# Step offsets of the softmax-sum range check and of the input-row prefetch in a hand-scheduled two-layer graph-attention kernel

A Trainium2 kernel in Tile, reviewed for correctness before it was run.

## The reference

~~~python
import numpy as np
import jax
import jax.numpy as jnp
def _softmax(x, axis=-1):
    return jax.nn.softmax(x, axis=axis)
def _gelu(x):
    return jax.nn.gelu(x, approximate=True)
def _silu(x):
    return jax.nn.silu(x)
def _sigmoid(x):
    return jax.nn.sigmoid(x)
def _layernorm(x, axis=-1, eps=1e-5):
    m = jnp.mean(x, axis=axis, keepdims=True)
    v = jnp.var(x, axis=axis, keepdims=True)
    return (x - m) / jnp.sqrt(v + eps)
def _scatter_add(tgt, idx, src, axis=0):
    return tgt.at[idx].add(src)
def _segment_sum(src, seg, n):
    return jax.ops.segment_sum(src, seg, n)
kernel_name = 'mk_adj_preln_d2_adj_256_1b63d0'
def setup_inputs(seed: int = 0):
    np.random.seed(seed)
    _w = jnp.asarray
    def _rec_inputs():
        import jax
        import jax.numpy as jnp
        _gk = jax.random.key(seed)
        x = -0.000929 + 1 * jax.random.normal(jax.random.fold_in(_gk, 1), (16, 1024, 256), jnp.float32)
        _w = (1.0 + jnp.arange(1024, dtype=jnp.float32)) ** -0.5
        _w = _w / _w.mean()
        _pij = jnp.clip(0.03125 * _w[:, None] * _w[None, :], 0.0, 1.0)
        _a = jax.random.uniform(jax.random.fold_in(_gk, 2), (16, 1024, 1024)) < _pij
        adj = _a.astype(jnp.int32)
        return x, adj
    x, adj = _rec_inputs()
    def _L0_gnn_setup():
        import jax, jax.numpy as jnp
        import numpy as np
        B, N, E, H = (2, 2048, 256, 4)
        DK = E // H
        key = jax.random.key(seed)
        ks = jax.random.split(key, 7)
        xav = lambda k, shape, fan_in, fan_out: jax.random.uniform(k, shape, minval=-1.0, maxval=1.0, dtype=jnp.float32) * np.sqrt(6.0 / (fan_in + fan_out))
        return {'node_embeddings': jax.random.normal(ks[0], (B, N, E), dtype=jnp.float32), 'adjacency_matrices': jax.random.randint(ks[1], (B, N, N), 0, 2, dtype=jnp.int32), 'Wq': xav(ks[2], (H, E, DK), E, DK), 'Wk': xav(ks[3], (H, E, DK), E, DK), 'Wv': xav(ks[4], (H, E, DK), E, DK), 'Wo': xav(ks[5], (E, E), E, E), 'bo': jnp.zeros((E,), dtype=jnp.float32)}
    _L0_gnn_all = _L0_gnn_setup()
    _L0_gnn_in = {k: v for k, v in _L0_gnn_all.items() if k in ('Wq', 'Wk', 'Wv', 'Wo', 'bo', )}
    del _L0_gnn_all
    def _L1_gnn_setup():
        import math
        import jax, jax.numpy as jnp
        import numpy as np
        B, N, E, H = (1, 4096, 256, 8)
        D = E // H
        key = jax.random.key(seed)
        ks = jax.random.split(key, 10)
        s = 1.0 / math.sqrt(E)
        return {'x': jax.random.normal(ks[0], (B, N, E), dtype=jnp.float32), 'adjacency': jax.random.randint(ks[1], (B, N, N), 0, 2, dtype=jnp.int32), 'Wq': jax.random.normal(ks[2], (E, E), dtype=jnp.float32) * s, 'bq': jnp.zeros((E,), dtype=jnp.float32), 'Wk': jax.random.normal(ks[3], (E, E), dtype=jnp.float32) * s, 'bk': jnp.zeros((E,), dtype=jnp.float32), 'Wv': jax.random.normal(ks[4], (E, E), dtype=jnp.float32) * s, 'bv': jnp.zeros((E,), dtype=jnp.float32), 'Wo': jax.random.normal(ks[5], (E, E), dtype=jnp.float32) * s, 'bo': jnp.zeros((E,), dtype=jnp.float32)}
    _L1_gnn_all = _L1_gnn_setup()
    _L1_gnn_in = {k: v for k, v in _L1_gnn_all.items() if k in ('Wq', 'bq', 'Wk', 'bk', 'Wv', 'bv', 'Wo', 'bo', )}
    del _L1_gnn_all
    return {
        "x": x,
        "adj": adj,
        "L0_gnn_Wq": _L0_gnn_in["Wq"],
        "L0_gnn_Wk": _L0_gnn_in["Wk"],
        "L0_gnn_Wv": _L0_gnn_in["Wv"],
        "L0_gnn_Wo": _L0_gnn_in["Wo"],
        "L0_gnn_bo": _L0_gnn_in["bo"],
        "L1_gnn_Wq": _L1_gnn_in["Wq"],
        "L1_gnn_bq": _L1_gnn_in["bq"],
        "L1_gnn_Wk": _L1_gnn_in["Wk"],
        "L1_gnn_bk": _L1_gnn_in["bk"],
        "L1_gnn_Wv": _L1_gnn_in["Wv"],
        "L1_gnn_bv": _L1_gnn_in["bv"],
        "L1_gnn_Wo": _L1_gnn_in["Wo"],
        "L1_gnn_bo": _L1_gnn_in["bo"],
    }
def reference(x, adj, L0_gnn_Wq, L0_gnn_Wk, L0_gnn_Wv, L0_gnn_Wo, L0_gnn_bo, L1_gnn_Wq, L1_gnn_bq, L1_gnn_Wk, L1_gnn_bk, L1_gnn_Wv, L1_gnn_bv, L1_gnn_Wo, L1_gnn_bo):
    import jax
    import jax.numpy as jnp
    def _L0_gnn_ref(node_embeddings, adjacency_matrices, Wq, Wk, Wv, Wo, bo):
        import jax, jax.numpy as jnp
        import numpy as np
        B, N, E, H = (2, 2048, 256, 4)
        DK = E // H
        Q = jnp.einsum('bnd,hde->bhne', node_embeddings, Wq)
        K = jnp.einsum('bnd,hde->bhne', node_embeddings, Wk)
        V = jnp.einsum('bnd,hde->bhne', node_embeddings, Wv)
        scale = 1.0 / np.sqrt(DK).astype(np.float32)
        scores = jnp.einsum('bhne,bhme->bhnm', Q, K) * scale
        mask = adjacency_matrices[:, None, :, :] > 0
        scores = jnp.where(mask, scores, -jnp.inf)
        attn = jax.nn.softmax(scores, axis=-1)
        heads = jnp.einsum('bhnm,bhme->bhne', attn, V)
        concat = heads.transpose(0, 2, 1, 3).reshape(node_embeddings.shape[0], node_embeddings.shape[1], E)
        return concat @ Wo.T + bo
    def _L1_gnn_ref(x, adjacency, Wq, bq, Wk, bk, Wv, bv, Wo, bo):
        import math
        import jax, jax.numpy as jnp
        import numpy as np
        B, N, E, H = (1, 4096, 256, 8)
        D = E // H
        b, n, e = x.shape
        def heads(y):
            return y.reshape(b, n, H, D).transpose(0, 2, 1, 3)
        q = heads(x @ Wq.T + bq)
        k = heads(x @ Wk.T + bk)
        v = heads(x @ Wv.T + bv)
        scores = jnp.einsum('bhnd,bhmd->bhnm', q, k) / math.sqrt(D)
        mask = adjacency[:, None, :, :] == 0
        scores = jnp.where(mask, -jnp.inf, scores)
        w = jax.nn.softmax(scores, axis=-1)
        out = jnp.einsum('bhnm,bhmd->bhnd', w, v)
        out = out.transpose(0, 2, 1, 3).reshape(b, n, e)
        return out @ Wo.T + bo
    h = jnp.maximum(_layernorm(x, axis=-1), 0.0)
    x = x + _L0_gnn_ref(h, adj, L0_gnn_Wq, L0_gnn_Wk, L0_gnn_Wv, L0_gnn_Wo, L0_gnn_bo)
    h = jnp.maximum(_layernorm(x, axis=-1), 0.0)
    x = x + _L1_gnn_ref(h, adj, L1_gnn_Wq, L1_gnn_bq, L1_gnn_Wk, L1_gnn_bk, L1_gnn_Wv, L1_gnn_bv, L1_gnn_Wo, L1_gnn_bo)
    return x
~~~

## The kernel before

This version deadlocked:

~~~text
DeadlockException: Deadlock detected!
Tile sums_1_0_1014 (needed by I-1015, InstDMACopy from kernel.py::258) is waiting for a slot of tag 'sums0' of pool 'small' (bufs=1); all of that tag's slots are held by sums_0_0_570.
Tile adj_2_2_1088 (needed by I-1089, InstDMACopy from kernel.py::92) is waiting for a slot of tag 'adj' of pool 'adjp' (bufs=1); all of that tag's slots are held by adj_2_1_956.
Tile py_0_0_1_1_1099 (needed by I-1100, InstMatmult from kernel.py::297) is waiting for a slot of tag 'ps_s' of pool 'ps_s' (bufs=3); all of that tag's slots are held by pq_0_1_0_0_1092, ps_1_0_1_1_0_0_1075, ps_1_0_1_1_0_1_1076.
If the tiles on a line above must be live at the same time, raise bufs= for their tag or give some of them another tag.
  line 816, in kernel: with _tile.TileContext(nc) as tc:
~~~

~~~python
import math
from contextlib import ExitStack
import concourse.bass as bass
import concourse.tile as tile
from concourse import mybir
from concourse.bass import ts
from concourse.masks import make_identity
from concourse._compat import with_exitstack
F32 = mybir.dt.float32
BF16 = mybir.dt.bfloat16
I32 = mybir.dt.int32
F8 = mybir.dt.float8e4
AF = mybir.ActivationFunctionType
ALU = mybir.AluOpType
PSUM = bass.MemoryType.PSUM
P = 128
EPS = 1e-5
HEADS = (4, 8)
LEAD = 2
LARGE = ("k", "q", "values", "end_half")
COUNTS = ("count", "count_added")
SUM_MIN, SUM_MAX = 1e-15, 1e15
BIG = 1e20
MASKED = 1e30
MIN_INIT = 1e28
class Weights:
    pass
def load_weights(nc, const, a):
    w, loads = Weights(), []
    def mat(src, name):
        t = const.tile([P, 2, 256], F32, tag=name, name=name)
        loads.append((t, src.rearrange("(c p) f -> p c f", p=P)))
        return t
    def row(src, name):
        t = const.tile([P, 256], F32, tag=name, name=name)
        loads.append((t, src.partition_broadcast(P)))
        return t
    def col(src, name):
        t = const.tile([P, 2], F32, tag=name, name=name)
        loads.append((t, src.rearrange("(c p) -> p c", p=P)))
        return t
    w.k, w.q, w.v, w.o = [], [], [], []
    def mats(layer):
        for kind, of in (("k", w.k), ("q", w.q), ("v", w.v), ("o", w.o)):
            of.append(mat(a[f"w{kind}{layer}"], f"w{kind}{layer}"))
    mats(0)
    w.bo = [row(a["bo0"], "bo0"), row(a["bo1"], "bo1")]
    w.bq = col(a["bq1"], "bq1")
    w.bk = col(a["bk1"], "bk1")
    w.bv = col(a["bv1"], "bv1")
    mats(1)
    w.ident = const.tile([P, P], F32, tag="ident", name="ident")
    make_identity(nc, w.ident)
    w.ones = const.tile([P, 64], F32, tag="ones", name="ones")
    nc.gpsimd.memset(w.ones, 1.0)
    w.mhalf = const.tile([P, 4], F32, tag="mhalf", name="mhalf")
    nc.gpsimd.memset(w.mhalf, -0.5)
    return w, loads
def fast_program(ctx, tc, a, w, loads, chk):
    nc = tc.nc
    x, adj, out = a["x"], a["adj"], a["out"]
    B, N, E = x.shape
    NT = N // P
    QH = N // 512
    xp = ctx.enter_context(tc.tile_pool(name="xp", bufs=3))
    adjp = ctx.enter_context(tc.tile_pool(name="adjp", bufs=1))
    actp = ctx.enter_context(tc.tile_pool(name="actp", bufs=2))
    work = ctx.enter_context(tc.tile_pool(name="work", bufs=2))
    pp = ctx.enter_context(tc.tile_pool(name="pp", bufs=2))
    small = ctx.enter_context(tc.tile_pool(name="small", bufs=2))
    ps_s = ctx.enter_context(tc.tile_pool(name="ps_s", bufs=3, space=PSUM))
    ps_o = ctx.enter_context(tc.tile_pool(name="ps_o", bufs=1, space=PSUM))
    dram = ctx.enter_context(
        tc.tile_pool(name="dram", bufs=4, space=bass.MemoryType.DRAM)
    )
    nc.vector.memset(chk, 1.0)
    nc.scalar.activation(chk, chk, AF.Identity)
    def psum_pair(name):
        return ps_s.tile([P, 2, 512], F32, tag="ps_s", name=name)
    xs = {}
    def open_x(b, half):
        t = xp.tile([P, 4, E], F32, tag=f"x{half}", name=f"x_{b}_{half}")
        nc.sync.dma_start(t, x[b, ts(half, 512), :].rearrange("(t p) e -> p t e", p=P))
        xs[b, half] = t
    class Mask:
        def __init__(self, b):
            self.b, self.src, self.flipped, self.m = b, {}, {}, {}
        def load(self, t, at=None):
            if at is None:
                at = adjp.tile([P, N], BF16, tag="adj", name=f"adj_{self.b}_{t}")
            self.src[t] = at
            nc.gpsimd.dma_start(at, adj[self.b, ts(t, P), :])
        def flip(self, t, to=None):
            if to is None:
                to = adjp.tile([P, NT, P], BF16, tag="adjT", name=f"adjT_{self.b}_{t}")
            self.flipped[t] = to
            nc.sync.dma_start_transpose(to, self.src.pop(t))
        def put(self, t):
            qh = t // 4
            if t % 4 == 0:
                self.m[qh] = actp.tile(
                    [P, NT, 512], F8, tag="mask", bufs=5, name=f"mask_{self.b}_{qh}"
                )
            nc.scalar.activation(
                self.m[qh][:, :, ts(t % 4, P)], self.flipped.pop(t), AF.Identity,
                bias=w.mhalf[:, 0:1], saturate=False,
            )
        def second(self, u):
            m = self.m[u // 4][:, ts(u % 4, 2), :]
            nc.vector.tensor_scalar(
                m, m, -0.5, 0.5, op0=ALU.not_equal, op1=ALU.subtract, saturate=False
            )
    class Inputs:
        def __init__(self, b, layer):
            self.b, self.layer, self.n = b, layer, f"{b}_{layer}"
            self.hn, self.hT, self.mv, self.rstd, self.shift = {}, {}, {}, {}, {}
            self.qT = {}
        def stats(self, half, tiles=range(4)):
            n = f"{self.n}_{half}"
            if 0 in tiles:
                self.mv[half] = small.tile([P, 4, 2], F32, tag="mv", name=f"mv_{n}")
            mv = self.mv[half]
            for i in tiles:
                stats = small.tile(
                    [P, nc.vector.BN_STATS_DIM], F32, tag="stats", bufs=1, name=f"st_{n}_{i}"
                )
                nc.vector.bn_stats(stats, xs[self.b, half][:, i, :])
                nc.vector.bn_aggr(mv[:, i, :], stats)
            if 3 in tiles:
                ve = small.tile([P, 4], F32, bufs=1, tag="ve", name=f"ve_{n}")
                nc.vector.tensor_scalar_add(ve, mv[:, :, 1], EPS)
                self.rstd[half] = small.tile([P, 4], F32, tag="rstd", bufs=3, name=f"rstd_{n}")
                nc.gpsimd.tensor_tensor(self.rstd[half], ve, w.mhalf, ALU.pow)
                less = small.tile([P, 4], F32, bufs=1, tag="less", name=f"less_{n}")
                nc.vector.tensor_scalar_mul(less, mv[:, :, 0], -1.0)
                self.shift[half] = small.tile([P, 4], F32, tag="shift", bufs=3, name=f"shift_{n}")
                nc.gpsimd.tensor_mul(self.shift[half], less, self.rstd[half])
        def norm(self, half, tiles=range(4)):
            n = f"{self.n}_{half}"
            if 0 in tiles:
                self.hn[half] = work.tile([P, 4, E], F32, tag="hn", bufs=1, name=f"hn_{n}")
            for i in tiles:
                nc.scalar.activation(
                    self.hn[half][:, i, :], xs[self.b, half][:, i, :], AF.Relu,
                    bias=self.shift[half][:, i : i + 1], scale=self.rstd[half][:, i : i + 1],
                )
        def add_bias(self, half):
            rows = xs[self.b, half]
            nc.gpsimd.dma_start(
                rows, w.bo[self.layer].unsqueeze(1).to_broadcast([P, 4, E]), accum_op=ALU.add
            )
        def turn(self, half):
            hn = self.hn.pop(half)
            self.hT[half] = actp.tile([P, 2, 512], F32, tag="hT", name=f"hT_{self.n}_{half}")
            pt = psum_pair(f"ph_{self.n}_{half}")
            for c in range(2):
                for i in range(4):
                    nc.tensor.transpose(pt[:, c, ts(i, P)], hn[:, i, ts(c, P)], w.ident)
            nc.scalar.copy(self.hT[half], pt)
        def kq(self, half, is_q):
            if half == 0 and not is_q:
                self.kT = actp.tile([P, 2, N], F32, tag="kT", name=f"kT_{self.n}")
                self.v = actp.tile([P, NT, E], F32, tag="v", name=f"v_{self.n}")
            if is_q:
                to = self.qT[half] = actp.tile(
                    [P, 2, 512], F32, tag="qT", bufs=3, name=f"qT_{self.n}_{half}"
                )
            else:
                to = self.kT[:, :, ts(half, 512)]
            wt = w.q if is_q else w.k
            pq = psum_pair(f"pq_{self.n}_{half}_{int(is_q)}")
            for m in range(2):
                for c in range(2):
                    nc.tensor.matmul(
                        pq[:, m, :], wt[self.layer][:, c, ts(m, P)], self.hT[half][:, c, :],
                        start=(c == 0), stop=(c == 1),
                    )
            if self.layer == 0:
                if is_q:
                    nc.vector.tensor_copy(to, pq)
                else:
                    nc.scalar.copy(to, pq)
            else:
                for m in range(2):
                    if is_q:
                        nc.vector.tensor_scalar_add(to[:, m, :], pq[:, m, :], w.bq[:, m : m + 1])
                    else:
                        nc.scalar.activation(
                            to[:, m, :], pq[:, m, :], AF.Identity, bias=w.bk[:, m : m + 1]
                        )
        def test(self):
            for k in range(self.sums.shape[1] // 32):
                for bound, op in ((SUM_MIN, ALU.is_ge), (SUM_MAX, ALU.is_le)):
                    nc.vector.scalar_tensor_tensor(
                        out=chk, in0=self.sums[:, ts(k, 32)], scalar=bound, in1=chk,
                        op0=op, op1=ALU.mult,
                    )
        def k(self, half):
            self.kq(half, False)
        def q(self, half):
            self.kq(half, True)
        def values(self, half):
            pv = psum_pair(f"pv_{self.n}_{half}").rearrange("p a (t e) -> p (a t) e", e=E)
            for i in range(4):
                for c in range(2):
                    nc.tensor.matmul(
                        pv[:, i, :], self.hT[half][:, c, ts(i, P)], w.v[self.layer][:, c, :],
                        start=(c == 0), stop=(c == 1),
                    )
            nc.scalar.copy(self.v[:, ts(half, 4), :], pv)
    class Step:
        pass
    class Group:
        def __init__(self, inp, mask, qh, g, half):
            self.inp, self.mask, self.qh, self.g, self.half = inp, mask, qh, g, half
            self.layer = inp.layer
            self.D = E // HEADS[self.layer]
            self.per = P // self.D
            self.scale = 1.0 / math.sqrt(self.D)
            self.n = f"{inp.n}_{qh}_{g}"
            self.n_f = self.per * 512 // P
            self.last = qh == QH - 1 and g == 1
            self.hurry = False
            self.brief = self.last
        def steps(self):
            n_j = NT if self.layer else NT // 2
            for j in range(n_j):
                st = Step()
                st.gr, st.j, st.n, st.last = self, j, f"{self.n}_{j}", j == n_j - 1
                yield st
        def count(self, p, start, stop):
            if start:
                self.s = ps_o.tile([P, 512], F32, tag="pz", name=f"pz_{self.n}")
            for r in range(self.per):
                nc.tensor.matmul(
                    self.s[r * self.D : (r + 1) * self.D, :], w.ones[:, : self.D], p[:, r, :],
                    start=start, stop=stop,
                )
        def count_added(self):
            self.count(self.t, True, True)
        def copy_out(self):
            if self.g == 0:
                self.half.cat = work.tile([P, 2, 512], F32, tag="cat", name=f"cat_{self.n}")
            nc.scalar.copy(self.half.cat[:, self.g, :], self.o)
        def lanes(self, t):
            return t.rearrange("r (c f) -> (r c) f", f=self.n_f)
        def spread(self):
            s = work.tile([P, 512], F32, tag="s", bufs=1, name=f"s_{self.n}")
            nc.scalar.copy(s, self.s)
            sd = dram.tile([self.per, 512], F32, tag=f"sd{self.layer}", name=f"sd_{self.n}")
            nc.sync.dma_start(sd, s.rearrange("(r d) q -> r d q", d=self.D)[:, 0, :])
            inp, k = self.inp, 2 * self.qh + self.g
            if k == 0:
                inp.sums = small.tile(
                    [P, 4 * self.n_f], F32, tag=f"sums{self.layer}", bufs=1, name=f"sums_{inp.n}"
                )
            self.sn = inp.sums[:, k * self.n_f : (k + 1) * self.n_f]
            nc.sync.dma_start(self.sn, self.lanes(sd))
        def invert(self):
            vn = small.tile([P, self.n_f], F32, tag="vn", bufs=1, name=f"vn_{self.n}")
            nc.vector.reciprocal(vn, self.sn)
            vd = dram.tile([self.per, 512], F32, tag=f"vd{self.layer}", name=f"vd_{self.n}")
            nc.sync.dma_start(self.lanes(vd), vn)
            self.inv = work.tile([P, 512], F32, tag="inv", bufs=1, name=f"inv_{self.n}")
            for r in range(self.per):
                nc.sync.dma_start(
                    self.inv[r * self.D : (r + 1) * self.D, :], vd[r].partition_broadcast(self.D)
                )
        def normalize(self):
            o = self.half.cat[:, self.g, :]
            nc.gpsimd.tensor_mul(o, o, self.inv)
        def finish(self):
            inp, qh = self.inp, self.qh
            inv = work.tile([P, 512], F32, tag="inv", bufs=1, name=f"inv_{self.n}")
            py = psum_pair(f"py_{self.n}").rearrange("p a (t e) -> p (a t) e", e=E)
            rows, cat = xs[inp.b, qh], self.half.cat
            dst = out[inp.b, ts(qh, 512), :].rearrange("(t p) e -> p t e", p=P)
            for h in range(2):
                q = ts(h, 256)
                nc.vector.reciprocal(inv[:, q], self.s[:, q])
                nc.vector.tensor_mul(cat[:, self.g, q], cat[:, self.g, q], inv[:, q])
                for i in (2 * h, 2 * h + 1):
                    for c in range(2):
                        nc.tensor.matmul(
                            py[:, i, :], cat[:, c, ts(i, P)], w.o[self.layer][:, c, :],
                            start=(c == 0), stop=(c == 1),
                        )
            for h in range(2):
                t = ts(h, 2)
                nc.vector.tensor_add(rows[:, t, :], py[:, t, :], rows[:, t, :])
                nc.sync.dma_start(dst[:, t, :], rows[:, t, :])
        def end_half(self):
            inp, qh = self.inp, self.qh
            py = psum_pair(f"py_{self.n}").rearrange("p a (t e) -> p (a t) e", e=E)
            for i in range(4):
                for c in range(2):
                    nc.tensor.matmul(
                        py[:, i, :], self.half.cat[:, c, ts(i, P)], w.o[self.layer][:, c, :],
                        start=(c == 0), stop=(c == 1),
                    )
            rows = xs[inp.b, qh]
            nc.vector.tensor_add(rows, py, rows)
            if self.layer:
                nc.sync.dma_start(
                    out[inp.b, ts(qh, 512), :].rearrange("(t p) e -> p t e", p=P), rows
                )
    def scores(st):
        gr = st.gr
        D = gr.D
        st.ps = [psum_pair(f"ps_{st.n}_{i}") for i in range(2)]
        st.blocks = []
        for i in range(4):
            r, kt = (i, st.j) if gr.layer else (i % 2, 2 * st.j + i // 2)
            st.blocks.append((r, kt))
            nc.tensor.matmul(
                st.ps[i // 2][:, i % 2, :],
                gr.inp.kT[r * D : (r + 1) * D, gr.g, ts(kt, P)],
                gr.inp.qT[gr.qh][r * D : (r + 1) * D, gr.g, :],
                start=True, stop=True,
            )
    def exponentials(st, between):
        gr = st.gr
        odd = st.j % 2
        st.p = pp.tile([P, 4, 512], F32, tag=f"p{odd}", bufs=2 if odd else 7, name=f"p_{st.n}")
        for i in range(2):
            half = st.p[:, ts(i, 2), :]
            kt = st.blocks[2 * i][1]
            nc.vector.scalar_tensor_tensor(
                out=half,
                in0=gr.mask.m[gr.qh][:, kt, :].unsqueeze(1).to_broadcast([P, 2, 512]),
                scalar=BIG, in1=st.ps[i], op0=ALU.mult, op1=ALU.min,
            )
            nc.scalar.activation(half, half, AF.Exp, scale=gr.scale)
            if i == 0:
                for f in between:
                    f()
    def weigh(st):
        gr = st.gr
        D = gr.D
        if st.j == 0:
            gr.o = ps_o.tile([P, 512], F32, tag="po", name=f"po_{gr.n}")
        for i, (r, kt) in enumerate(st.blocks):
            h = gr.g * gr.per + r
            nc.tensor.matmul(
                gr.o[r * D : (r + 1) * D, :], gr.inp.v[:, kt, h * D : (h + 1) * D],
                st.p[:, i, :], start=(kt == 0), stop=(kt == NT - 1),
            )
    def add_tiles(one, two):
        a, b = one.p[:, 0:2, :], one.p[:, 2:4, :]
        nc.vector.tensor_add(a, a, b)
        engine = nc.vector if one.j else nc.gpsimd
        engine.tensor_add(b, two.p[:, 0:2, :], two.p[:, 2:4, :])
        nc.gpsimd.tensor_add(a, a, b)
        if one.j:
            nc.gpsimd.tensor_add(a, a, one.gr.t)
        one.gr.t = a
    def layer_steps(inp, mask):
        steps = []
        for qh in range(QH):
            half = Step()
            for g in range(2):
                steps += Group(inp, mask, qh, g, half).steps()
        return steps
    class Stream:
        def __init__(self, steps):
            self.steps, self.due = steps, {}
        def large(self, i):
            return any(
                f.__name__ in LARGE for f, _ in self.due.get(i, [])
            )
        def later(self, i, f, *args):
            self.due.setdefault(i, []).append((f, args))
        def rank(self, entry):
            return entry[0].__name__ in ("turn", *LARGE)
        def run(self):
            steps = self.steps
            n = len(steps)
            waiting = []
            for i in range(n + LEAD):
                now = steps[i] if i < n else None
                if i >= LEAD:
                    waiting.append(steps[i - LEAD])
                if now:
                    scores(now)
                copies = []
                if i % 2 or not self.large(i):
                    for st in waiting:
                        weigh(st)
                    for st in waiting:
                        if st.gr.layer:
                            self.count_steps(i, st)
                        if st.last:
                            copies.append(st.gr.copy_out)
                            self.end_group(i, st.gr)
                    waiting = []
                due = self.due.pop(i, [])
                for f, args in due:
                    if f.__name__ in COUNTS:
                        f(*args)
                if now:
                    exponentials(now, copies)
                else:
                    for f in copies:
                        f()
                if i % 2 and 3 <= i <= n and steps[i - 2].gr.layer == 0:
                    add_tiles(steps[i - 3], steps[i - 2])
                for f, args in sorted(due, key=self.rank):
                    if f.__name__ not in COUNTS:
                        f(*args)
            while self.due:
                for f, args in self.due.pop(min(self.due)):
                    f(*args)
        def accumulate(self, one, two):
            nc.gpsimd.dma_start(one, two, accum_op=ALU.add)
        def count_steps(self, i, st):
            gr, j = st.gr, st.j
            if gr.hurry and j >= NT - 2:
                if st.last:
                    self.counted(i, gr)
                gr.count(st.p, False, st.last)
            elif j % 2:
                one = self.steps[i - LEAD - 1].p
                if not gr.brief and j == 7:
                    self.accumulate(gr.two, gr.one)
                nc.gpsimd.tensor_add(one, one, st.p)
                if gr.hurry:
                    self.later(i + 2, gr.count, one, j == 1, False)
                elif j == 1:
                    gr.one = one
                elif j == 3:
                    self.accumulate(one, gr.one)
                    gr.one = one
                    if gr.brief:
                        self.later(i + 6, gr.count, one, True, False)
                elif gr.brief:
                    self.later(i + (4 if j == 5 else 2), gr.count, one, False, st.last)
                elif j == 5:
                    gr.two = one
                else:
                    self.later(i + 3, self.accumulate, one, gr.two)
                    self.later(i + 8, gr.count, one, True, True)
        def counted(self, i, gr):
            for entry in [e for e in self.due.get(i, []) if e[0] == gr.count]:
                self.due[i].remove(entry)
                gr.count(*entry[1])
        def end_group(self, i, gr):
            if gr.hurry:
                for f in (gr.spread, gr.finish, gr.inp.test):
                    self.later(i, f)
                return
            if gr.layer == 0:
                self.later(i + 4, gr.count_added)
                at = 4, 6, 8, 11
            else:
                at = (2, 5, 8, 11) if gr.brief else (8, 10, 13, 17)
            for k, f in zip(at, (gr.spread, gr.invert, gr.normalize)):
                self.later(i + k, f)
            if gr.last:
                self.later(i + (7 if gr.layer else 37), gr.inp.test)
            if gr.g == 1:
                self.later(i + at[3], gr.end_half)
    def open_w(n):
        for _ in range(n):
            t, src = loads.pop(0)
            nc.sync.dma_start(t, src)
    masks = [Mask(b) for b in range(B)]
    inputs = [[Inputs(b, layer) for b in range(B)] for layer in range(2)]
    mask, inp = masks[0], inputs[0][0]
    open_x(0, 0)
    stage = [pp.tile([P, 4, N], BF16, tag="p0", bufs=7, name=f"adj_0{i}") for i in range(4)]
    stage_t = pp.tile([P, 4, NT, P], BF16, tag="p1", bufs=2, name="adjT_0")
    def load(u):
        masks[u // NT].load(u % NT, stage[u // 4][:, u % 4, :])
    for u in range(4):
        load(u)
    open_w(3)
    open_x(0, 1)
    inp.stats(0)
    inp.norm(0)
    inp.stats(1)
    inp.turn(0)
    def flip(u):
        masks[u // NT].flip(u % NT, stage_t[:, u, :, :] if u < 4 else None)
    def put(u):
        masks[u // NT].put(u % NT)
    flip(0)
    flip(1)
    open_w(1)
    inp.k(0)
    inp.norm(1)
    for u in range(4, NT):
        load(u)
    inp.q(0)
    inp.turn(1)
    put(0)
    put(1)
    inp.values(0)
    flip(2)
    open_x(1, 0)
    flip(3)
    open_w(5)
    open_x(1, 1)
    inp.k(1)
    put(2)
    put(3)
    inp.q(1)
    inp.values(1)
    open_w(len(loads))
    for half in range(QH):
        inp.add_bias(half)
    def bias_of_v():
        pb = psum_pair("pb")[:, 0, :E]
        for c in range(2):
            nc.tensor.matmul(
                pb, w.bv[:, c : c + 1].to_broadcast([P, P]), w.o[1][:, c, :],
                start=(c == 0), stop=(c == 1),
            )
        nc.vector.tensor_add(w.bo[1], pb, w.bo[1])
    steps = layer_steps(inputs[0][0], masks[0])
    first, second = {0: 0}, {}
    for b in range(B):
        if b + 1 < B:
            first[b + 1] = len(steps)
            steps += layer_steps(inputs[0][b + 1], masks[b + 1])
        second[b] = len(steps)
        steps += layer_steps(inputs[1][b], masks[b])
    for st in steps[-2 * NT :]:
        st.gr.brief = True
    steps[-1].gr.hurry = True
    stream = Stream(steps)
    later = stream.later
    def norms(inp, half, *at):
        for i, f in zip(at, (inp.stats, inp.stats, inp.norm, inp.norm)):
            later(i, f, half, (0, 1) if i in (at[0], at[2]) else (2, 3))
        later(at[3] + 1, inp.add_bias, half)
    def half_inputs(inp, half, *at):
        for i, f in zip(at, (inp.turn, inp.k, inp.q, inp.values)):
            later(i, f, half)
    for u in range(4, 2 * NT):
        if u >= NT:
            later(u - 7, load, u)
        later(u - 4, flip, u)
        later(u - 3, put, u)
    later(9, bias_of_v)
    norms(inputs[0][1], 0, 0, 1, 3, 4)
    half_inputs(inputs[0][1], 0, 5, 6, 8, 10)
    norms(inputs[0][1], 1, 3, 4, 6, 7)
    half_inputs(inputs[0][1], 1, 11, 12, 14, 16)
    for b in range(B - 1):
        mine, a, c = inputs[1][b], first[b + 1], second[b]
        if b == 0:
            norms(mine, 0, a + 5, a + 6, a + 8, a + 9)
            half_inputs(mine, 0, a + 11, a + 12, a + 14, a + 14)
            norms(mine, 1, a + 13, a + 14, a + 15, c)
            half_inputs(mine, 1, c + 1, c + 3, c + 6, c + 4)
        else:
            norms(mine, 0, a - 15, a - 14, a - 12, a - 11)
            half_inputs(mine, 0, a - 9, a, a + 4, a + 6)
            norms(mine, 1, a - 11, a - 10, a - 8, a - 7)
            half_inputs(mine, 1, a - 3, a + 8, c, a + 10)
        for i, u in zip((2, 4, 6, 8, 10, 11, 12, 14), range(NT)):
            later(a + i, masks[b].second, u)
        if b + 2 < B:
            other, mask = inputs[0][b + 2], masks[b + 2]
            later(a + 1, open_x, b + 2, 0)
            later(a + 11, open_x, b + 2, 1)
            if b == 0:
                norms(other, 0, a + 14, a + 15, c + 2, c + 3)
                half_inputs(other, 0, c + 5, c + 8, c + 10, c + 14)
                norms(other, 1, c + 3, c + 4, c + 6, c + 7)
                half_inputs(other, 1, c + 9, c + 16, c + 20, c + 26)
            else:
                norms(other, 0, a + 11, a + 12, a + 13, a + 15)
                half_inputs(other, 0, c + 1, c + 6, c + 8, c + 10)
                norms(other, 1, c + 1, c + 2, c + 3, c + 5)
                half_inputs(other, 1, c + 7, c + 16, c + 20, c + 26)
            for i, t in zip((7, 12, 17, 22, 33, 37, 41, 45), range(NT)):
                later(a + i - 5 + (t > 4), mask.load, t)
                later(a + i - 2, mask.flip, t)
                later(a + i, mask.put, t)
        else:
            last, e = inputs[1][b + 1], c + 32
            norms(last, 0, c + 5, c + 6, c + 8, c + 9)
            half_inputs(last, 0, c + 11, c + 14, c + 16, c + 20)
            norms(last, 1, c + 13, c + 14, c + 16, c + 17)
            half_inputs(last, 1, c + 19, c + 24, e + 6, e + 4)
            for u in range(NT):
                later(c + 8 + 2 * u, masks[b + 1].second, u)
    stream.run()
def verdict(ctx, tc, w, chk):
    nc = tc.nc
    work = ctx.enter_context(tc.tile_pool(name="vwork", bufs=1))
    ps = ctx.enter_context(tc.tile_pool(name="vps", bufs=1, space=PSUM))
    row = work.tile([P, 1], F32, tag="row", name="row")
    nc.vector.tensor_reduce(row, chk, mybir.AxisListType.X, ALU.min)
    tot = ps.tile([1, 1], F32, tag="tot", name="tot")
    nc.tensor.matmul(tot, row, w.ones[:, 0:1], start=True, stop=True)
    bad = work.tile([1, 1], I32, tag="bad", name="bad")
    nc.vector.tensor_scalar(bad, tot, -1.0, float(P), op0=ALU.mult, op1=ALU.add)
    return bad
def careful_program(ctx, tc, a, w):
    nc = tc.nc
    x, adj, out = a["x"], a["adj"], a["out"]
    B, N, E = x.shape
    NT = N // P
    actp = ctx.enter_context(tc.tile_pool(name="cact", bufs=1))
    work = ctx.enter_context(tc.tile_pool(name="cwork", bufs=2))
    small = ctx.enter_context(tc.tile_pool(name="csmall", bufs=4))
    ps_s = ctx.enter_context(tc.tile_pool(name="cps_s", bufs=2, space=PSUM))
    ps_t = ctx.enter_context(tc.tile_pool(name="cps_t", bufs=2, space=PSUM))
    ps_o = ctx.enter_context(tc.tile_pool(name="cps_o", bufs=1, space=PSUM))
    def layer_of(b, layer, xt):
        H = HEADS[layer]
        D = E // H
        per = P // D
        scale = 1.0 / math.sqrt(D)
        hT = actp.tile([P, 2, N], F32, tag="hT", name=f"c_hT_{layer}")
        qT = actp.tile([P, 2, N], F32, tag="qT", name=f"c_qT_{layer}")
        kT = actp.tile([P, 2, N], F32, tag="kT", name=f"c_kT_{layer}")
        v = actp.tile([P, NT, E], F32, tag="v", name=f"c_v_{layer}")
        for t in range(NT):
            n = f"c_{layer}_{t}"
            stats = small.tile([P, nc.vector.BN_STATS_DIM], F32, tag="stats", name=f"st_{n}")
            nc.vector.bn_stats(stats, xt[:, t, :])
            mv = small.tile([P, 2], F32, tag="mv", name=f"mv_{n}")
            nc.vector.bn_aggr(mv, stats)
            ve = small.tile([P, 1], F32, tag="ve", name=f"ve_{n}")
            nc.vector.tensor_scalar_add(ve, mv[:, 1:2], EPS)
            rstd = small.tile([P, 1], F32, tag="rstd", name=f"rstd_{n}")
            nc.gpsimd.tensor_tensor(rstd, ve, w.mhalf[:, 0:1], ALU.pow)
            hn = work.tile([P, E], F32, tag="hn", name=f"hn_{n}")
            nc.vector.tensor_scalar(
                hn, xt[:, t, :], mv[:, 0:1], rstd, op0=ALU.subtract, op1=ALU.mult
            )
            pt = ps_t.tile([P, 2, P], F32, tag="t", name=f"pht_{n}")
            for c in range(2):
                nc.tensor.transpose(pt[:, c, :], hn[:, ts(c, P)], w.ident)
            nc.vector.tensor_scalar_max(hT[:, :, ts(t, P)], pt, 0.0)
        for t in range(NT):
            pv = ps_t.tile([P, E], F32, tag="t", name=f"c_pv_{layer}_{t}")
            for c in range(2):
                nc.tensor.matmul(
                    pv, hT[:, c, ts(t, P)], w.v[layer][:, c, :], start=(c == 0), stop=(c == 1)
                )
            nc.scalar.copy(v[:, t, :], pv)
        for half in range(N // 512):
            for m in range(2):
                for wt, dst in ((w.k[layer], kT), (w.q[layer], qT)):
                    is_q = dst is qT
                    pq = ps_t.tile(
                        [P, 512], F32, tag="t", name=f"c_pq_{layer}_{half}_{m}_{int(is_q)}"
                    )
                    for c in range(2):
                        nc.tensor.matmul(
                            pq, wt[:, c, ts(m, P)], hT[:, c, ts(half, 512)],
                            start=(c == 0), stop=(c == 1),
                        )
                    to = dst[:, m, ts(half, 512)]
                    if layer == 0:
                        nc.vector.tensor_scalar_mul(to, pq, -1.0 if is_q else 1.0)
                    elif is_q:
                        nc.vector.tensor_scalar(
                            to, pq, w.bq[:, m : m + 1], -1.0, op0=ALU.add, op1=ALU.mult
                        )
                    else:
                        nc.vector.tensor_scalar_add(to, pq, w.bk[:, m : m + 1])
        for t in range(NT):
            n = f"c_{layer}_{t}"
            ad = work.tile([P, N], I32, tag="ad", name=f"ad_{n}")
            nc.sync.dma_start(ad, adj[b, ts(t, P), :])
            mask = work.tile([P, N], F32, tag="mask", name=f"mask_{n}")
            nc.gpsimd.tensor_scalar(
                mask, ad, 0.0, MASKED,
                op0=ALU.is_le if layer == 0 else ALU.is_equal, op1=ALU.mult,
            )
            low = small.tile([P, H], F32, tag="low", name=f"low_{n}")
            tot = small.tile([P, H], F32, tag="tot", name=f"tot_{n}")
            o = ps_o.tile([P, H, D], F32, tag="o", name=f"po_{n}")
            for h in range(H):
                c, r0 = h // per, (h % per) * D
                s = ps_s.tile([P, N], F32, tag="s", name=f"ps_{n}_{h}")
                for half in range(N // 512):
                    nc.tensor.matmul(
                        s[:, ts(half, 512)], qT[r0 : r0 + D, c, ts(t, P)],
                        kT[r0 : r0 + D, c, ts(half, 512)], start=True, stop=True,
                    )
                sm = work.tile([P, N], F32, tag="sm", name=f"sm_{n}_{h}")
                nc.vector.tensor_tensor_reduce(
                    out=sm, in0=s, in1=mask, scale=scale, scalar=MIN_INIT,
                    op0=ALU.add, op1=ALU.min, accum_out=low[:, h : h + 1],
                )
                p = work.tile([P, N], F32, tag="p", name=f"p_{n}_{h}")
                nc.scalar.activation(
                    p, sm, AF.Exp, bias=low[:, h : h + 1], scale=-1.0,
                    accum_out=tot[:, h : h + 1],
                )
                for q in range(2):
                    pt = ps_t.tile([P, 4, P], F32, tag="t", name=f"ppt_{n}_{h}_{q}")
                    for k in range(4):
                        nc.tensor.transpose(pt[:, k, :], p[:, ts(4 * q + k, P)], w.ident)
                    sb = work.tile([P, 4, P], F32, tag="pT", name=f"pT_{n}_{h}_{q}")
                    nc.vector.tensor_copy(sb, pt)
                    for k in range(4):
                        kt = 4 * q + k
                        nc.tensor.matmul(
                            o[:, h, :], sb[:, k, :], v[:, kt, h * D : (h + 1) * D],
                            start=(kt == 0), stop=(kt == NT - 1),
                        )
            inv = small.tile([P, H], F32, tag="inv", name=f"inv_{n}")
            nc.vector.reciprocal(inv, tot)
            cat = work.tile([P, E], F32, tag="cat", name=f"cat_{n}")
            nc.vector.tensor_tensor(
                cat.rearrange("p (h d) -> p h d", h=H), o,
                inv.unsqueeze(2).to_broadcast([P, H, D]), ALU.mult,
            )
            pt = ps_t.tile([P, 2, P], F32, tag="t", name=f"pct_{n}")
            for c in range(2):
                nc.tensor.transpose(pt[:, c, :], cat[:, ts(c, P)], w.ident)
            catT = work.tile([P, 2, P], F32, tag="catT", name=f"catT_{n}")
            nc.vector.tensor_copy(catT, pt)
            py = ps_t.tile([P, E], F32, tag="t", name=f"py_{n}")
            for c in range(2):
                nc.tensor.matmul(
                    py, catT[:, c, :], w.o[layer][:, c, :], start=(c == 0), stop=(c == 1)
                )
            y = work.tile([P, E], F32, tag="y", name=f"y_{n}")
            nc.vector.tensor_add(y, py, w.bo[layer])
            nc.vector.tensor_add(xt[:, t, :], xt[:, t, :], y)
    with tc.For_i(0, B, 1) as b:
        xt = actp.tile([P, NT, E], F32, tag="x", name="c_x")
        nc.sync.dma_start(xt, x[b, :, :].rearrange("(t p) e -> p t e", p=P))
        for layer in range(2):
            layer_of(b, layer, xt)
        nc.sync.dma_start(out[b, :, :].rearrange("(t p) e -> p t e", p=P), xt)
@with_exitstack
def kernel_body(
    ctx: ExitStack,
    tc: tile.TileContext,
    x: bass.AP,
    adj: bass.AP,
    wq0: bass.AP,
    wk0: bass.AP,
    wv0: bass.AP,
    wo0: bass.AP,
    bo0: bass.AP,
    wq1: bass.AP,
    bq1: bass.AP,
    wk1: bass.AP,
    bk1: bass.AP,
    wv1: bass.AP,
    bv1: bass.AP,
    wo1: bass.AP,
    bo1: bass.AP,
    out: bass.AP,
):
    nc = tc.nc
    a = dict(
        x=x, adj=adj, wq0=wq0, wk0=wk0, wv0=wv0, wo0=wo0, bo0=bo0, wq1=wq1, bq1=bq1,
        wk1=wk1, bk1=bk1, wv1=wv1, bv1=bv1, wo1=wo1, bo1=bo1, out=out,
    )
    B = x.shape[0]
    const = ctx.enter_context(tc.tile_pool(name="const", bufs=1))
    w, loads = load_weights(nc, const, a)
    chk = const.tile([P, 32], F32, tag="chk", name="chk")
    with ExitStack() as fast, tc.manual_schedule():
        fast_program(fast, tc, a, w, loads, chk)
    bad = verdict(ctx, tc, w, chk)
    flag = nc.values_load(bad[0:1, 0:1], min_val=0, max_val=P)
    with tc.If(flag > 0):
        with ExitStack() as careful:
            careful_program(careful, tc, a, w)
_OUT = ((16, 1024, 256), "float32")
def kernel(**inputs):
    import numpy as _np
    import concourse.bacc as _bacc
    import concourse.tile as _tile
    from concourse import mybir as _mybir
    from concourse.bass_utils import run_bass_kernel_spmd as _run
    def given(name):
        return _np.asarray(inputs[name])
    def heads_last(w):
        return w.transpose(1, 0, 2).reshape(w.shape[1], -1)
    laid = {
        "x": given("x"),
        "adj": given("adj"),
        "wq0": heads_last(given("L0_gnn_Wq")),
        "wk0": heads_last(given("L0_gnn_Wk")),
        "wv0": heads_last(given("L0_gnn_Wv")),
        "wo0": given("L0_gnn_Wo").T,
        "bo0": given("L0_gnn_bo"),
        "wq1": given("L1_gnn_Wq").T,
        "bq1": given("L1_gnn_bq"),
        "wk1": given("L1_gnn_Wk").T,
        "bk1": given("L1_gnn_bk"),
        "wv1": given("L1_gnn_Wv").T,
        "bv1": given("L1_gnn_bv"),
        "wo1": given("L1_gnn_Wo").T,
        "bo1": given("L1_gnn_bo"),
    }
    nc = _bacc.Bacc("TRN2", target_bir_lowering=False, num_devices=1)
    arrays, args = {}, []
    for name, a in laid.items():
        a = _np.ascontiguousarray(a)
        arrays[f"in_{name}_dram"] = a
        args.append(
            nc.dram_tensor(
                f"in_{name}_dram", a.shape, _mybir.dt.from_np(a.dtype), kind="ExternalInput"
            ).ap()
        )
    shape, dtype = _OUT
    args.append(
        nc.dram_tensor(
            "out_0_dram", shape, _mybir.dt.from_np(_np.dtype(dtype)), kind="ExternalOutput"
        ).ap()
    )
    with _tile.TileContext(nc) as tc:
        kernel_body(tc, *args)
    r = _run(nc, [arrays], core_ids=[0])
    return r.results[0]["out_0_dram"]
~~~

## The change

The kernel runs two pre-norm masked attention layers over 16 batches as one hand-ordered stream of steps, with helper work queued at fixed step offsets. This version runs batch 0's layer-0 range check 7 steps after its last group ends instead of 37, so the single `sums0` buffer is free when batch 1's first sums arrive. It also loads the rows of batch b+2 two steps later, after the output store that frees the slot they reuse. Arithmetic, tile shapes and buffer counts stay as they were.

~~~diff
--- before.py
+++ after.py
@@ -455,9 +455,9 @@
                 at = (2, 5, 8, 11) if gr.brief else (8, 10, 13, 17)
             for k, f in zip(at, (gr.spread, gr.invert, gr.normalize)):
                 self.later(i + k, f)
             if gr.last:
-                self.later(i + (7 if gr.layer else 37), gr.inp.test)
+                self.later(i + (7 if gr.layer or gr.inp.b == 0 else 37), gr.inp.test)
             if gr.g == 1:
                 self.later(i + at[3], gr.end_half)
     def open_w(n):
         for _ in range(n):
@@ -561,10 +561,10 @@
         for i, u in zip((2, 4, 6, 8, 10, 11, 12, 14), range(NT)):
             later(a + i, masks[b].second, u)
         if b + 2 < B:
             other, mask = inputs[0][b + 2], masks[b + 2]
-            later(a + 1, open_x, b + 2, 0)
-            later(a + 11, open_x, b + 2, 1)
+            later(a + 3, open_x, b + 2, 0)
+            later(a + 13, open_x, b + 2, 1)
             if b == 0:
                 norms(other, 0, a + 14, a + 15, c + 2, c + 3)
                 half_inputs(other, 0, c + 5, c + 8, c + 10, c + 14)
                 norms(other, 1, c + 3, c + 4, c + 6, c + 7)
~~~

## The check

The check is the build for the chip, then a run in the instruction-level simulator with its race detector on. The run must end, and the outputs must be finite and agree with the reference within bounds. The ways it can end:

A. it passes
B. a data race: two accesses to the same memory (SBUF, PSUM or DRAM) that nothing orders, a PSUM bank conflict among them
C. a semaphore race: a wait that different increments can meet, or an increment or clear that is not ordered with a wait and can change what the wait sees
D. deadlock or hang: instructions wait on each other for ever, whether the build finds the cycle, the simulator stops, or the run times out
E. NaN or inf turns up in an output or on the way
F. wrong values: finite, but they differ from the reference by more than the check allows
G. a read of memory that was never written or still holds another tile's data, or an access out of bounds
H. the build refuses the kernel: no space, an operand or instruction that the hardware rules do not allow, or a check of the builder such as low-precision accumulation
I. the chip stops the program with an error

## The review, before the run

The order is manual, so each engine follows program order. The schedule cannot deadlock over slots if, at each tile's first write, fewer than `bufs` tiles of that tag still have a use later in the code. Layer 0 takes 16 steps per batch and layer 1 takes 32, so, for b up to 14, `first[b+1]` = 16+48b and `second[b]` = 32+48b. A group's last step has an odd index and is weighed two steps later, also odd, so the delay at even steps never moves `end_group`.

**`sums0` (bufs=1).**
- Batch 0's last layer-0 group is weighed at i=17: spread 21, invert 23, test formerly 54, now 24. Batch 1's first group is weighed at 21, and its spread writes `sums_1_0` at 25. Since 24 < 25, the reported cycle (DMA waits for test, test sits behind a reciprocal that waits for the DMA) is gone.
- All four slices of `sums_0_0` are written by step 21, so the earlier test reads nothing unwritten.
- Batch 1 still uses 37: test 33+37=70, next first write 73. The period of 48 keeps this margin; for batches 14 and 15 it is 694 against 697.

**`sums1`.** Test is at `second`+40 and the next first write at `second`+65. At the end, where the spacing is 32, it is 744 against 753.

**`x0`/`x1` (bufs=3).** `x_{b+2}` reuses the slot of `x_{b-1}`.
- Half 0 of `x_{b-1}` is stored by `end_half` at 48b+18. The load was at `a + 1` = 48b+17, ahead of that store on the same sync queue, and is now at 48b+19.
- Half 1 is stored at 48b+28. The load was at 48b+27 and is now at 48b+29.
- First readers are at `a + 11` and `c + 1` (`a + 14` and `c + 3` for b=0), each later than its own load.

**Other slots, in the same terms.**
- `cat` (2): allocations at 21, 29, 69, 77 against releases at 20, 28, 66, 76. Safe by one step in the tightest cases.
- `inv` (1): a normal group's normalize and the following brief group's invert share a step. The stable sort keeps the earlier-queued normalize first. `finish` also follows the preceding normalize.
- `mask` (5): `mask_2_1` at 49, `mask_0_0` last read at 47; `mask_3_1` at 97, `mask_1_0` at 95.
- `kT`, `v`, `hT` (2) and `qT` (3) never exceed their counts. The closest is `kT_1_1` at 64, after the last scores from `kT_0_1` at 63.
- `hn`, `adj`, `adjT` (1): each turn, flip or put precedes the next first write. The opening loads go to `stage`, not to `adj`.
- `p0` (7) peaks near 5. `p1` (2) is released two steps after use.
- `ps_s` (3): two score tiles or one helper tile at a time. `pz` and `po`: the copy out precedes the next start. PSUM totals 6+2 banks.

**Space.** The fast pools and constants come to about 212,770 bytes per partition. The Trainium skill's "SBUF — State Buffer" page gives about 208 KiB (212,992 bytes) usable. It fits narrowly, and the change allocates nothing.

**Ordering.** All shared data are Tile tiles, the DRAM bounce tiles `sd` and `vd` included, so dependencies are tracked. The test changes only `chk`, on VectorE alone.

**Numerics.** The mask is ±0.5 times 1e20, and min then exp gives exact zeros. Expected row degree is at least about 16, so an empty row is very unlikely. The range test covers unshifted softmax, and the head layout in `cat` matches `w.o`. Layer-1 keys of half 1 for batch 0 arrive at 35 and are first needed at 36.

The place that deserves the least trust is the one-step margins in `cat`, `sums0` and `x`, since the earlier build stopped near step 28 and never tried the rest.

A 86%, B 2%, C 1%, D 5%, E 1%, F 2%, G 1%, H 1%, I 1%

Forecast: A

## The result

The version passed the check. It also gave the right result on a Trainium2 chip.

## Why

The order rests on `tc.manual_schedule()`, taken here to mean that each engine runs its instructions in code order. A slot cycle is then excluded if every tile's last use comes before, in code order, the first write that reuses its slot. The earlier deadlock message fits that reading.

**`sums0`, settled by the earlier build.** Batch 0's layer 0 is steps 0 to 15. Its last group is weighed at step 17, and batch 1's first group (steps 16 to 19) at step 21.
- In the version before, `spread` has the first write of `sums_1_0` at step 25. The `test` that last reads `sums_0_0` came at 17+37=54. So the waiter stood before the release in code order.
- Batch 1's `nc.vector.reciprocal(vn, self.sn)` at step 27 needs that DMA. `test` runs on the same engine and stood behind the reciprocal. That closes the cycle.
- The other two lines of the message follow from it. `adj_2_2` (step 28) waits for the flip of `adj_2_1` (step 26), which is earlier in code but stuck on the sync queue behind the step-25 DMA. `py_0_0_1_1` (step 28) waits for slots held by two score tiles, whose consumers sit on VectorE behind the reciprocal, and by `pq_0_1_0_0`, whose copy sits on ScalarE behind the exponentials of those score tiles.
- `7 if gr.layer or gr.inp.b == 0 else 37` puts batch 0's test at step 24. That is after the last slice is written at 21 and before the reuse at 25.

Batch 0 is special because batch 1's layer 0 follows it directly. For later batches 32 layer-1 steps lie between, so 37 still fits: 70 against 73, then the same with period 48.

How far it could slip (counted, not run): 8 would still hold, since `test` is queued at step 17 and `spread` at 21 and the sort is stable. With 9 or 10 the `test` comes after the write in code order but still ahead of the step-27 reciprocal on VectorE, so the cycle above does not close; with 11 it stands behind the reciprocal and the old cycle returns. With 3 the test would read a slice that is not yet written.

**`x0` and `x1`, counted only.** The slot of `x_0_0` is needed again by `open_x(3, 0)`. The store that frees it is in `end_half`, at 49+17=66. The old load, `a + 1`, fell at step 65 on the same sync queue, ahead of that store, so the load would have blocked its own release. The earlier build stopped near step 28 and never got there; that cycle was not run.

`a + 3` gives 67. `a + 2` would give 66 and still fail, because `rank` sorts `end_half` last in its step (not run). Half 1 has the same shape: store at 76, load formerly 75, now 77. The first readers are at 75 and 81.

**`cat` (2 slots).** The third tile is first written at 21 and the first released at 20. The fourth is at 29 against 28, and the eighth at 77 against 76. One step more in `at[3]` for the layer-0 or brief group would put release and reuse in one step. There `copy_out` runs inside `exponentials`, before `end_half`, so the code-order condition would no longer hold. That alone does not show a deadlock, since `copy_out` runs on ScalarE and the matmuls that release the slot on TensorE (not run).

**PSUM accumulation.** In `weigh`, heads share one bank but take separate 64- or 32-partition ranges, so a `start` of one head does not clear another head's bits. In `values`, two groups share a bank, but each finishes both `c` trips before the next starts.

**Numbers.** Every softmax sum is bounded by `test` before the result is trusted, and the sparsest row expects about 16 neighbours.

**Not settled.** No run had only one of the two edits, so the need for the second rests on counting. The flag's value is not shown, so nothing printed says whether `careful_program` ran. The exact SBUF total is not shown, only that the build accepted it.

## On a chip

The Trainium skill's page "PSUM — Partial Sum Buffer" says a wrong first-matmul flag gives wrong numbers and no error. Here a run on a Trainium2 chip also gave the right result, which shows it for that run. Other inputs, and the slow path behind `flag > 0`, rest on nothing shown.

## The review in hindsight

The forecast was right. The deciding step was to restate the slot question as code order and put numbers on it: "test formerly 54, now 24" against the write at 25, with the full cycle through the reciprocal. That explains the reported deadlock and why the new offset removes it.

The second decisive step was to carry the same count past the place where the earlier build stopped. The review found that the old row load at 48b+17 stood ahead of the freeing store at 48b+18 on one queue, so by that count the second edit was needed as well. It also checked `cat`, which the change does not touch but which has equally thin margins.

One small gap remains. The review lists `sums0` among the "one-step margins" without looking at ties inside a step for those tags, as it did for `inv`. Queue order and `rank` decide those of `sums0` and `x`: a tie would have been harmless for `sums0` and fatal for the row load. This does not alter the result. Its SBUF figure is stated without the sum; the pass confirms only that the kernel fits.

## What to carry to other kernels

When steps are ordered by hand and a tag has one slot, write down for each trip the step of the last use and the step of the next first write, and check the first trips separately, because their spacing can differ from the steady state. A deadlock report covers only what the build reached, so count the same margins for the tags that come into reuse later. Where steps are ordered by hand and a load and the store that frees its slot share a queue, the store must come first in code order.
